# A change to a kernel

A Trainium2 kernel in raw Bass. Each change is traced through the code before it is run; then its result is given, and at the end why.

## The inputs

From the reference program:

~~~python
kernel_name = 'mk_early_fusion_embed_d1_tok_img1024_r4_98c23c'
~~~

The reference program's inputs, by name, type and shape:

~~~text
x: float32 [8, 3, 96, 96]
x_txt: int32 [8, 128]
mask_BS_i1_0: int32 [8, 128]
L0_tok_W: float32 [256, 768]
L0_tok_b: float32 [256]
L0_tok_cls_token: float32 [1, 1, 256]
L0_tok_pos_embedding: float32 [1, 37, 256]
L0_txt_token_W: float32 [30522, 256]
L0_txt_pos_W: float32 [128, 256]
L0_txt_type_W: float32 [2, 256]
L0_txt_ln_w: float32 [256]
L0_txt_ln_b: float32 [256]
L0_attn_Wq: float32 [256, 256]
L0_attn_bq: float32 [256]
L0_attn_Wk: float32 [256, 256]
L0_attn_bk: float32 [256]
L0_attn_Wv: float32 [256, 256]
L0_attn_bv: float32 [256]
L0_attn_Wo: float32 [256, 256]
L0_attn_bo: float32 [256]
L0_ffn_W1: float32 [4, 256, 1024]
L0_ffn_b1: float32 [4, 1024]
L0_ffn_W2: float32 [4, 1024, 256]
L0_ffn_b2: float32 [4, 256]
L0_ffn_Wg: float32 [256, 4]
L0_ffn_bg: float32 [4]
~~~

## The kernel

This version passes the check below. Parts that the changes do not touch are left out, as marked.

~~~python
import numpy as np
import concourse.bass as bass
from concourse import mybir
from contextlib import ExitStack
f32 = mybir.dt.float32
f16 = mybir.dt.float16
bf16 = mybir.dt.bfloat16
i32 = mybir.dt.int32
u32 = mybir.dt.uint32
ALU = mybir.AluOpType
ACT = mybir.ActivationFunctionType
AX = mybir.AxisListType
B, TXT, PATCHES = 8, 128, 36
IMG = PATCHES + 1
T = IMG + TXT
D, HEADS, HD = 256, 16, 16
ROT = HD // 2
PDIM = 768
FF, NE = 1024, 4
VOCAB = 30522
P = 128
K2 = D // P
KP = PDIM // P
KF = FF // P
GRP = 4
Q2 = T - P
QB = 64
QB0 = T - QB
IPB = 3
IT = -(-B // IPB)
TILES = B + IT
CAP = 14
assert CAP == (B * T + NE * (P - 1)) // P
NJ = CAP
NONE = 1 << 20
WS = 64.0
EPS = 1e-5
LNP = float(np.log(1024.0))
SC = 1.0 / np.sqrt(np.float32(HD))
TG = 4
CH = 3
HC2 = 8
PH = HEADS // K2
def img_rows(i):
    n = min(IPB, B - IPB * i)
    return n, n * IMG
class Steps:
    LEAD = 4
    def __init__(self, sem, names, by=1):
        self.sem, self.names, self.by = sem, list(names), by
        self.head = self.LEAD * len(self.names) * by
    def at(self, r, name=None):
        k = len(self.names) if name is None else self.names.index(name) + 1
        return r * (len(self.names) * self.by) + (k * self.by + self.head)
def program(nc, tok_tab, patches, w_patch, base_pos, base_add, pos_txt, ids, types, w_small, cols, rows_b,
            w_exp, c_f32, c_bits, out):
    ctx = ExitStack()
    with ctx:
        def sb(name, shape, dt):
            return ctx.enter_context(nc.sbuf_tensor(name, shape, dt))
        def sem(name):
            return ctx.enter_context(nc.semaphore(name))
        def steps(name, names, by=1):
            return Steps(sem(name), names.split(), by)
        cf = sb("cf", [P, CF_N], f32)
        ident = cf[:, CF["ident"]:CF["ident"] + P]
        cosw = cf[:, CF["cos"]:CF["cos"] + T]
        sinw = cf[:, CF["sin"]:CF["sin"] + T]
        fold = cf[:, CF["fold"]:CF["fold"] + QB]
        headmask = cf[:, CF["headmask"]:CF["headmask"] + GRP]
        rowid = cf[:, CF["rowid"]:CF["rowid"] + TILES]
        lanes = cf[:, CF["lanes"]:CF["lanes"] + P]
        order = cf[:, CF["order"]:CF["order"] + TILES * NE].rearrange("p (r e) -> p r e", r=TILES)
        jrow = cf[:, CF["jrow"]:CF["jrow"] + NJ]
        tile_no = cf[:, CF["tile_no"]:CF["tile_no"] + NJ]
        tile_rows = cf[:, CF["tile_rows"]:CF["tile_rows"] + NJ]
        cb = sb("cb", [P, CB_N], bf16)
        identb = cb[:, CB["ident"]:CB["ident"] + P]
        mask_a = cb[:, CB["mask_a"]:CB["mask_a"] + P]
        mask_b = cb[:, CB["mask_b"]:CB["mask_b"] + T]
        mask_t = cb[:, CB["mask_t"]:CB["mask_t"] + T]
        mask_t2 = cb[:, CB["mask_t2"]:CB["mask_t2"] + Q2]
        before = cb[:, CB["before"]:CB["before"] + P]
# ... lines 84 to 89 left out
        yo = [shared[:, (4 + i) * D:(5 + i) * D] for i in range(2)]
        res = shared[:, 6 * D:(6 + NJ) * D].rearrange("p (j n) -> p j n", j=NJ)
        wst = [shared[:, i * K2 * FF:(i + 1) * K2 * FF] for i in range(2)]
        kz = [shared[:, kz_at + i * HEADS * T // 2:kz_at + (i + 1) * HEADS * T // 2].bitcast(f16)
              .rearrange("p (h n) -> p h n", h=HEADS) for i in range(2)]
        wp = wst[0][:, 0:KP * D].rearrange("p (k n) -> p k n", k=KP)
        xp = wst[1][:, 0:KP * B * IMG].rearrange("p (k n) -> p k n", k=KP)
        wsm = shared[:, kz_at:kz_at + W_SMALL]
        wsh = sb("wsh", [P, W_SMALL], f16)
        wsl = sb("wsl", [P, W_SMALL], f16)
        def small(w, base, width):
            return w[:, base:base + K2 * width].rearrange("p (k n) -> p k n", k=K2)
        col = sb("col", [P, COLS], f32)
        bqk64 = sb("bqk64", [P, 4], f32)
        rb = sb("rb", [P, ROWS], f32)
        def row(name, n=1):
            return rb[:, RB[name]:RB[name] + n * D]
        WN = K2 * FF
        assert WN == KF * D and 2 * NE == B
        SEG = WN // P
        whl = sb("whl", [P, SEG, 2, 2 * NE * P], f16)
        ids_sb = sb("ids_sb", [P, B], i32)
        types_i = sb("types_i", [P, B], i32)
        types_f = sb("types_f", [P, B], f32)
        lnp = sb("lnp", [P, 1], f32)
        gelu_first = sb("gelu_first", [P, 1], f32)
        neghalf = sb("neghalf", [P, 4], f32)
        h_txt = sb("h_txt", [P, B, D], f32)
        h_img = sb("h_img", [P, IT, D], f32)
        base1 = sb("base1", [P, D], f32)
        base2 = sb("base2", [P, D], f32)
        x1 = sb("x1", [P, IT, D], f32)
        x1flat = x1[:, :, :].rearrange("p i n -> p (i n)")
        yn = x1flat[:, 0:K2 * T].rearrange("p (k n) -> p k n", k=K2)
        rden = x1flat[:, K2 * T:2 * K2 * T]
        xT = sb("xT", [P, 2, K2, B, T], f16)
# ... lines 126 to 193 left out
        gh = [o[:, 0:FF].rearrange("p (k n) -> p k n", k=KF) for o in old]
        gl = [o[:, FF:2 * FF].rearrange("p (k n) -> p k n", k=KF) for o in old]
        xs = [o[:, 2 * FF:2 * FF + 2 * D].rearrange("p (a k n) -> p a k n", a=2, k=K2) for o in old]
        gf = junk[:, :, :].rearrange("p e n -> p (e n)").rearrange("p (k n) -> p k n", k=KF)
        bank = [ctx.enter_context(nc.psum_tensor(f"bank{i}", [P, 512], f32)) for i in range(8)]
        bQ, bK, bV, bM, bS, bY = bank[0], bank[1], bank[2], bank[3:5], bank[5:7], bank[7]
        scr = [nc.dram_tensor(f"scr{i}", (2, 2, P // GRP, GRP, T), f16, kind="Internal").ap() for i in range(2)]
        tokrows = nc.dram_tensor("tokrows", (B * T, 2 * D), f32, kind="Internal").ap()
# ... lines 202 to 249 left out
        wlo = steps("wlo", "l0 l1")
        total_ps, rank_ps, rows_ps = sem("total_ps"), sem("rank_ps"), sem("rows_ps")
        sort = Steps(sem("sort"), SORT_STEPS)
        sort.head = 0
        gat = [sem(f"gat{i}") for i in range(2)]
        idg, ids_out = steps("idg", "c"), steps("ids_out", "c")
        hbs = steps("hbs", "b")
        xtp = steps("xtp", "t")
        xsh = steps("xsh", "h")
        xsl = steps("xsl", "l")
        l1 = steps("l1", "a b")
        gel = steps("gel", " ".join(f"g{i}" for i in range(KF)))
        gsp_h = steps("gsp_h", "a b")
        gsp_l = steps("gsp_l", "a b")
        l2 = steps("l2", "o")
        yok = steps("yok", "l o")
        osc = [sem(f"osc{i}") for i in range(2)]
        chunks = [("d0", 0, HC2), ("d1", HC2, HC2)] + [(f"c{c}", CH * c, min(CH, HEADS - CH * c))
                                                       for c in range(-(-HEADS // CH))]
        head_at = [K2 * j + PH * k + u for k in range(K2) for u in range(2) for j in range(P // 32)]
        LANES_A = 8
        SCR = 64
        STK = 64
        block = ctx.enter_context(nc.Block())
        @block.sync
        def _(sp):
            for i in range(2):
                sp.sem_inc(stk_in[i], STK * Steps.LEAD)
            for i in range(3):
                sp.sem_inc(store[i], 16 * Steps.LEAD)
            sp.dma_start(ids_sb[:, :], ids).then_inc(ld_ids, 16)
# ... lines 281 to 296 left out
            def w_load(n, par):
                sp.dma_start(wst[par], w_exp[bass.ds(n, 1), :, :].rearrange("e p n -> (e p) n")).then_inc(ld_w[par], 16)
            sp.wait_ge(emb_ps, 1)
            w_load(0, 0)
            w_load(1, 1)
            def unstack(b, par, half):
                sp.wait_ge(rope.sem, rope.at(b, "lo"))
                sp.sem_inc(spare, 1)
                sp.wait_ge(rope_hi.sem, rope_hi.at(b))
                sp.wait_ge(stk_in[par], STK * Steps.LEAD + half * STK)
                sp.sem_inc(spare, 1)
                for w in range(2):
                    for a in range(2):
                        sp.dma_start(scr[par][w, a].rearrange("p g n -> g p n"), parts[par][:, a, w, :])\
                            .then_inc(scr_w[par], 16)
            def stack(b, par, half):
                sp.wait_ge(scr_w[par], half * SCR + SCR)
                sp.wait_ge(sps.sem, sps.at(b - 2))
                sp.sem_inc(spare, 1)
                for a in range(2):
                    sp.dma_start(stk[par][64 * a:64 * a + 64, 0, :, :].rearrange("p g n -> p (g n)"),
                                 scr[par][0, a].rearrange("p g n -> p (g n)").unsqueeze(0)
                                 .to_broadcast([2, 32, GRP * T])).then_inc(stk_in[par], 16)
                    sp.dma_start(stk[par][64 * a:64 * a + 64, 1, :, :].rearrange("p g n -> p (g n)"),
                                 scr[par][1].rearrange("c p g n -> (c p) (g n)")).then_inc(stk_in[par], 16)
            def keep(b, buf):
                sp.wait_ge(fin[0].sem, fin[0].at(b, "x"))
                sp.sem_inc(spare, 1)
                sp.dma_start(tokrows[bass.ds(b * T + IMG, TXT), :], rows[buf][:, :]).then_inc(store[buf], 16)
            def keep_img(i):
                n, m = img_rows(i)
                sp.wait_ge(fin[1].sem, fin[1].at(i, "x"))
                for j in range(n):
                    sp.dma_start(tokrows[(IPB * i + j) * T:(IPB * i + j) * T + IMG, :],
                                 rows[2][j * IMG:(j + 1) * IMG, :]).then_inc(store[2], 16)
            def weights(t, par):
                sp.wait_ge(wlo.sem, wlo.at(t))
                sp.sem_inc(spare, 1)
                w_load(t + 2, par)
# ... lines 336 to 361 left out
        def _(pool):
# ... lines 363 to 365 left out
            for b in range(B):
                pool.indirect_dma_start(h_txt[:, b, :], None, tok_tab,
                                        bass.IndirectOffsetOnAxis(ids_sb[:, b:b + 1], 0)).then_inc(te_in[b // TG], 16)
            pool.memset(neghalf[:, :], -0.5)
            for i in range(2):
# ... lines 371 to 386 left out
            def group(x, g):
                return x[:, TG * g:TG * g + TG]
            def inverse_std_txt(u, g):
                st = (txt_a, txt_b)[u]
                pool.wait_ge(st.sem, st.at(g, "v"))
                pool.tensor_tensor(group(rs_txt[:, u, :], g), group(ve_txt[:, u, :], g), neghalf[:, 0:TG], ALU.pow)\
                    .then_inc(txt_rs[u].sem, 1)
            def bias_txt(g):
                pool.wait_ge(ld_ln, 16)
                pool.wait_ge(txt_w.sem, txt_w.at(g))
                h = group(h_txt[:, :, :], g)
                pool.tensor_tensor(h, h, row("ln_b").unsqueeze(1).to_broadcast([P, TG, D]), ALU.add)\
                    .then_inc(txt_bias.sem, 1)
# ... lines 400 to 405 left out
            def w_small_low(c):
                pool.wait_ge(wsplit_a, 2)
                pool.tensor_tensor(wsl[:, c], wsm[:, c], wsh[:, c], ALU.subtract).then_inc(wsplit_p, 1)
            inverse_std_txt(1, 0)
            w_small_low(slice(0, K2 * 4 * P))
# ... lines 411 to 418 left out
            for i in range(IT):
                n, m = img_rows(i)
                pool.tensor_tensor(h_img[0:m, i, :], h_img[0:m, i, :], row("bo")[0:m, :], ALU.add).then_inc(img_rs, 1)
            def image_columns(b):
                pool.wait_ge(yt_hi.sem, yt_hi.at(b))
                pool.wait_ge(yt_lo.sem, yt_lo.at(b))
                pool.tensor_copy(yTi[:, :, bass.ds(b, 1), :].rearrange("p a b n -> p a (b n)"),
                                 yT[:, :, :, 0:IMG].rearrange("p a k n -> p (a k) n")).then_inc(yti.sem, 1)
            def inverse_std(r, u):
                pool.wait_ge(fin[u].sem, fin[u].at(r, "m"))
                pool.sem_inc(spare, 1)
                pool.tensor_scalar(gve[u][:, :], gmv[u][:, 1:2], EPS, None, ALU.add).then_inc(fin_rs[u].sem, 1)
                pool.wait_ge(fin_rs[u].sem, fin_rs[u].at(r, "e"))
                pool.tensor_tensor(grs[u][:, :], gve[u][:, :], neghalf[:, 0:1], ALU.pow).then_inc(fin_rs[u].sem, 1)
            def w_low(n, par, k):
                c = k * WN // 2
                pool.wait_ge(w64.sem, w64.at(n, f"h{k}"))
                hi, lo = (whl[:, k * SEG // 2:(k + 1) * SEG // 2, a, bass.ds(n * P, P)] for a in range(2))
                pool.tensor_tensor(lo, wst[par][:, c:c + WN // 2].rearrange("p (s m) -> p s m", m=P), hi, ALU.subtract)\
                    .then_inc(wlo.sem, 1)
            def batch(t, par, prev=True, img=None):
                w_low(t, par, 0)
                w_low(t, par, 1)
                if img is not None:
                    inverse_std(img, 1)
                if prev:
                    image_columns(t - 1)
                    inverse_std(t - 1, 0)
            batch(0, 0, prev=False)
            with pool.Fori(0, 2) as i:
                batch(2 * i + 1, 1)
                batch(2 * i + 2, 0)
            batch(5, 1)
            batch(6, 0, img=0)
            batch(7, 1, img=1)
# ... lines 454 to 460 left out
            def gather(j, par):
                pool.tensor_copy(from_ids[par][:, :], from_rows[:, bass.ds(j, 1)]).then_inc(idg.sem, 1)
                pool.wait_ge(idg.sem, idg.at(j - 2))
                pool.sem_inc(spare, 1)
                pool.indirect_dma_start(xg[par][:, :], None, tokrows,
                                        bass.IndirectOffsetOnAxis(from_ids[par][:, :], 0)).then_inc(gat[par], 16)
            def scatter_out(j, par):
                pool.tensor_copy(to_ids[par][:, :], to_rows[:, bass.ds(j, 1)]).then_inc(ids_out.sem, 1)
                pool.wait_ge(ids_out.sem, ids_out.at(j))
                pool.wait_ge(yok.sem, yok.at(j))
                pool.sem_inc(spare, 1)
                pool.indirect_dma_start(out, bass.IndirectOffsetOnAxis(to_ids[par][:, :], 0),
                                        yo[par], None,
                                        bounds_check=B * T - 1, oob_is_err=False).then_inc(osc[par], 16)
            def gather_next(j, par):
                pool.wait_ge(xtp.sem, xtp.at(j - 2))
                pool.wait_ge(hbs.sem, hbs.at(j - 2))
                gather(j, par)
            for j in range(2):
                pool.indirect_dma_start(xg[j][:, :], None, tokrows,
                                        bass.IndirectOffsetOnAxis(from_rows[:, j:j + 1], 0)).then_inc(gat[j], 16)
            pool.wait_ge(sort.sem, sort.at(0, "to_rows"))
            for j in (2, 3):
# ... lines 484 to 497 left out
        def _(act):
            for s in (rope_hi, v_ok, nm_hi, ex, yt_hi, w64, gel):
                act.sem_inc(s.sem, s.head)
            def normalise_txt(u, g):
                act.wait_ge(txt_off[u].sem, txt_off[u].at(g))
                for k in range(TG):
                    b = TG * g + k
                    act.activation(h_txt[:, b, :] if u == 0 else x1t[g][:, k, :], h_txt[:, b, :], ACT.Identity,
                                   bias=off_txt[:, u, b:b + 1], scale=rs_txt[:, u, b:b + 1]).then_inc(txt_n[u].sem, 1)
            def transposed_txt(g):
                for q in range(TG // 2 * g, TG // 2 * (g + 1)):
                    act.wait_ge(tt_ps, q + 1)
                    act.activation(xT[:, 0, :, 2 * q:2 * q + 2, IMG:T],
                                   bank[3 + q][:, :].rearrange("p (k b n) -> p k b n", k=K2, b=2), ACT.Copy)\
                       .then_inc(tt_hi, 1)
            normalise_txt(0, 0)
            act.wait_ge(ld_small, 48)
            act.activation(wsm, wsm, ACT.Copy, scale=WS).then_inc(wsplit_a, 1)
            normalise_txt(0, 1)
            act.wait_ge(wsplit_a, 1)
            act.activation(wsh[:, :], wsm, ACT.Copy).then_inc(wsplit_a, 1)
            act.activation(bqk64[:, :], col[:, 0:4], ACT.Copy, scale=WS).then_inc(wsplit_a, 1)
            normalise_txt(1, 0)
            for i in range(IT):
# ... lines 522 to 528 left out
            def rope_high(b, par, half):
                act.wait_ge(rope.sem, rope.at(b, "rot"))
                if not isinstance(half, int) or half > 0:
                    act.wait_ge(scr_w[par], half * SCR)
                act.activation(parts[par][:, 0, :, :], rot[:, :, :], ACT.Copy).then_inc(rope_hi.sem, 1)
            def v_rows(b, par):
                act.wait_ge(qkv.sem, qkv.at(b, "v"))
                act.wait_ge(yps.sem, yps.at(b - 2))
                act.activation(vv[par][:, :, 0:HD], bV[:, 0:D].rearrange("p (h n) -> p h n", h=HEADS), ACT.Copy,
                               scale=1 / WS).then_inc(v_ok.sem, 1)
                act.activation(vv2[par][0:Q2, :, 0:HD], bV[0:Q2, D:2 * D].rearrange("p (h n) -> p h n", h=HEADS), ACT.Copy,
                               scale=1 / WS).then_inc(v_ok.sem, 1)
            def exps(b, n):
                name, h0, hn = chunks[n]
                act.wait_ge(sps.sem, sps.at(b, name))
                act.wait_ge(yps.sem, yps.at(b - 1))
                m, w, to = (Q2, Q2, pr2) if name[0] == "d" else (P, T, pr)
                act.activation(to[0:m, h0:h0 + hn, :], bS[n % 2][0:m, 0:hn * w].rearrange("p (h n) -> p h n", h=hn),
                               ACT.Exp, bias=lnp[0:m, :], scale=SC).then_inc(ex.sem, 1)
            def turned(b):
                act.wait_ge(ynorm.sem, ynorm.at(b))
                act.wait_ge(wops[0].sem, wops[0].at(b - 1))
                act.wait_ge(yti.sem, yti.at(b - 1))
                for k in range(K2):
                    act.activation(yT[:, 0, k, :], yn[:, k, :], ACT.Identity, bias=col[:, 4 + k:5 + k])\
                       .then_inc(yt_hi.sem, 1)
            def maxima(b, par):
                act.wait_ge(mps.sem, mps.at(b, "t"))
                act.wait_ge(sps.sem, sps.at(b - 2))
                act.activation(nm[par][0:HEADS, :], bM[0][0:HEADS, 0:T], ACT.Copy, scale=-1.0).then_inc(nm_hi.sem, 1)
            def w_scale(n, par, half, k):
                c = slice(k * WN // 2, (k + 1) * WN // 2)
                act.wait_ge(ld_w[par], half * 16 + 16)
                act.activation(wst[par][:, c], wst[par][:, c], ACT.Copy, scale=WS).then_inc(w64.sem, 1)
            def w_high(n, par, k):
                c = k * WN // 2
                act.wait_ge(w64.sem, w64.at(n, f"s{k}"))
                act.activation(whl[:, k * SEG // 2:(k + 1) * SEG // 2, 0, bass.ds(n * P, P)],
                               wst[par][:, c:c + WN // 2].rearrange("p (s m) -> p s m", m=P), ACT.Copy)\
                   .then_inc(w64.sem, 1)
            def batch(t, par, half, prev=True, ahead=2):
                exps(t, 0)
                exps(t, 1)
                if prev:
                    turned(t - 1)
                exps(t, 2)
                if ahead >= 1:
                    w_scale(t + 1, 1 - par, half, 0)
                exps(t, 3)
                if ahead == 2:
                    rope_high(t + 2, par, half + (1 - par))
                exps(t, 4)
                exps(t, 5)
                if ahead >= 1:
                    w_high(t + 1, 1 - par, 0)
                exps(t, 6)
                exps(t, 7)
                if ahead >= 1:
                    maxima(t + 1, 1 - par)
                    w_scale(t + 1, 1 - par, half, 1)
                    w_high(t + 1, 1 - par, 1)
                if ahead == 2:
                    v_rows(t + 2, par)
# ... lines 592 to 610 left out
            def gelus(j):
                e = act.value_load(expert_of[0:1, bass.ds(j, 1)], min_val=0, max_val=NE - 1)
                for n in range(KF):
                    if n % 4 == 0:
                        half = "ab"[n // 4]
                        act.wait_ge(l1.sem, l1.at(j, half))
                        act.wait_ge(gsp_l.sem, gsp_l.at(j - 1, half))
                    act.activation(gf[:, n, :], bank[1 + n // 4][:, (n % 4) * P:(n % 4 + 1) * P], ACT.Gelu,
                                   bias=col[:, bass.ds(e * KF + (6 + n), 1)], scale=1 / WS).then_inc(gel.sem, 1)
            act.wait_ge(sort.sem, sort.at(0, "expert_of"))
            gelus(0)
# ... lines 622 to 626 left out
        def _(dve):
# ... lines 628 to 631 left out
            def group(x, g):
                return x[:, TG * g:TG * g + TG]
            def over_tiles(x):
                return x.unsqueeze(1).to_broadcast([P, TG, D])
# ... lines 636 to 649 left out
            def embed_txt(g):
                dve.wait_ge(te_in[g], 16 * TG)
                for k in range(TG):
                    b = TG * g + k
                    v.scalar_tensor_tensor(h_txt[:, b, :], typd[:, :], types_f[:, b:b + 1], h_txt[:, b, :],
                                           ALU.mult, ALU.add).then_inc(txt_a.sem, 1)
                dve.wait_ge(txt_a.sem, txt_a.at(g, f"e{TG - 1}"))
                h = group(h_txt[:, :, :], g)
                v.tensor_tensor(h, h, over_tiles(ptype[:, :]), ALU.add).then_inc(txt_a.sem, 1)
            def offset_txt(u, g):
                dve.wait_ge(txt_rs[u].sem, txt_rs[u].at(g))
                v.scalar_tensor_tensor(group(off_txt[:, u, :], g), group(mv_txt[:, u, :, 0], g), -1.0,
                                       group(rs_txt[:, u, :], g), ALU.mult, ALU.mult).then_inc(txt_off[u].sem, 1)
            def weigh_txt(g):
                dve.wait_ge(ld_ln, 16)
                dve.wait_ge(txt_n[0].sem, txt_n[0].at(g))
                h = group(h_txt[:, :, :], g)
                v.tensor_tensor(h, h, over_tiles(row("ln_w")), ALU.mult).then_inc(txt_w.sem, 1)
            def transposed_txt(g):
                for q in range(TG // 2 * g, TG // 2 * (g + 1)):
                    dve.wait_ge(tt_hi, q + 1)
                    x = xT[:, :, :, 2 * q:2 * q + 2, IMG:T]
                    v.tensor_tensor(x[:, 1], bank[3 + q][:, :].rearrange("p (k b n) -> p k b n", k=K2, b=2), x[:, 0],
                                    ALU.subtract).then_inc(tt_lo, 1)
# ... lines 674 to 733 left out
            def rope_low(b, par, half):
                dve.wait_ge(rope_hi.sem, rope_hi.at(b))
                if not isinstance(half, int) or half > 0:
                    dve.wait_ge(scr_w[par], half * SCR)
                v.tensor_tensor(parts[par][:, 1, :, :], rot[:, :, :], parts[par][:, 0, :, :], ALU.subtract)\
                 .then_inc(rope.sem, 1)
            def spread(b, par, half):
                dve.wait_ge(stk_in[par], STK * (Steps.LEAD + 1) + half * STK)
                dve.wait_ge(sps.sem, sps.at(b - 2))
                kv = kz[par][:, :, :].rearrange("p (g h) n -> p g h n", g=GRP)
                for h in range(GRP):
                    v.tensor_scalar(kv[:, :, h, :], stk[par][:, 1, :, :], headmask[:, h:h + 1], None, ALU.mult)\
                     .then_inc(kz_ok.sem, 1)
# ... lines 747 to 760 left out
            def maxima_low(b, par):
                dve.wait_ge(nm_hi.sem, nm_hi.at(b))
                dve.wait_ge(sps.sem, sps.at(b - 2))
                v.scalar_tensor_tensor(nm[par][32:32 + HEADS, :], bM[0][0:HEADS, 0:T], -1.0, nm[par][0:HEADS, :],
                                       ALU.mult, ALU.subtract).then_inc(nm_lo.sem, 1)
            def normalise(b):
                dve.wait_ge(yps.sem, yps.at(b))
                v.reciprocal(rden, bK[:, 0:K2 * T]).then_inc(ynorm.sem, 1)
                dve.wait_ge(ynorm.sem, ynorm.at(b, "r"))
                v.tensor_tensor(yn.rearrange("p k n -> p (k n)"), bY[:, 0:K2 * T], rden, ALU.mult)\
                 .then_inc(ynorm.sem, 1)
            def turned(b):
                dve.wait_ge(yt_hi.sem, yt_hi.at(b))
                for k in range(K2):
                    v.scalar_tensor_tensor(yT[:, 1, k, :], yn[:, k, :], col[:, 4 + k:5 + k], yT[:, 0, k, :],
                                           ALU.add, ALU.subtract).then_inc(yt_lo.sem, 1)
            def residual_rows(r, u, buf, bk, kept, residual, m=P):
                dve.wait_ge(wops[u].sem, wops[u].at(r))
                dve.wait_ge(store[buf], kept)
                hr = rows[buf][0:m, D:2 * D]
                v.scalar_tensor_tensor(hr, bk[0:m, 0:D], 1 / WS, residual, ALU.mult, ALU.add).then_inc(fin[u].sem, 1)
            def statistics(r, u, buf, m=P):
                hr = rows[buf][0:m, D:2 * D]
                dve.wait_ge(fin[u].sem, fin[u].at(r, "h"))
                dve.sem_inc(spare, 1)
                v.bn_stats(g6[u][0:m, :], hr).then_inc(fin[u].sem, 1)
                dve.wait_ge(fin[u].sem, fin[u].at(r, "s"))
                dve.wait_ge(fin_rs[u].sem, fin_rs[u].at(r - 1))
                dve.sem_inc(spare, 1)
                v.bn_aggr(gmv[u][0:m, :], g6[u][0:m, :]).then_inc(fin[u].sem, 1)
# ... lines 791 to 806 left out
            def text_rows(b):
                return h_txt[:, bass.ds(b, 1), :].rearrange("p b n -> p (b n)")
            L = Steps.LEAD
            def batch(t, par, half, before, prev=True, ahead=2, img=None):
                if prev:
                    normalise(t - 1)
                if ahead == 2:
                    rotate(t + 2, 0)
                if img is not None:
                    m = img_rows(img)[1]
                    residual_rows(img, 1, 2, bQ, 16 * (L + IPB * img), h_img[0:m, img, :], m)
                    statistics(img, 1, 2, m)
                if prev:
                    turned(t - 1)
                if ahead >= 1:
                    spread(t + 1, 1 - par, before + 1)
                if ahead == 2:
                    rotate(t + 2, 1)
                if img is not None:
                    gate(img, 1, 2, B + img, img_rows(img)[1])
                if ahead >= 1:
                    maxima(t + 1, 0)
                if prev:
                    residual_rows(t - 1, 0, 1 - par, bQ, 16 * L + before * 16, text_rows(t - 1))
                    statistics(t - 1, 0, 1 - par)
                if ahead >= 1:
                    maxima(t + 1, 1)
                if ahead == 2:
                    rope_low(t + 2, par, half + 1)
                if ahead >= 1:
                    maxima(t + 1, 2)
                if ahead >= 1:
                    maxima(t + 1, 3)
                if prev:
                    gate(t - 1, 0, 1 - par, t - 1, parts=(0,))
                if ahead >= 1:
                    maxima_low(t + 1, 1 - par)
                if prev:
                    gate(t - 1, 0, 1 - par, t - 1, parts=(1,))
# ... lines 846 to 878 left out
            def link(ins, name):
                ins.then_inc(sort.sem, 1)
                dve.wait_ge(sort.sem, sort.at(0, name))
            def over_e(x):
                return x.unsqueeze(2).to_broadcast([P, TILES, NE])
            def over_r(x, n):
                return x.unsqueeze(1).to_broadcast([P, TILES, n])
# ... lines 886 to 913 left out
            v.tensor_tensor(id_in_tile[:, :, :], in_tile[:, :, :], rowid.unsqueeze(2).to_broadcast([P, TILES, NJ]),
                            ALU.mult).then_inc(sort.sem, 1)
            for r0, r1 in ((0, LANES_A), (LANES_A, TILES)):
                v.tensor_tensor(in_lane[:, r0:r1, :], lanes.unsqueeze(1).to_broadcast([P, r1 - r0, P]),
# ... lines 918 to 924 left out
            link(v.tensor_reduce(expert_f[:, 0:NJ], behind[:, :, :].rearrange("p e j -> p j e"), AX.X, ALU.add), "expert")
# ... lines 926 to 933 left out
            def expert_x(j, par):
                dve.wait_ge(xtp.sem, xtp.at(j))
                dve.wait_ge(l1.sem, l1.at(j - 2))
                xt = bank[0][:, 0:D].rearrange("p (k n) -> p k n", k=K2)
                v.tensor_copy(xs[par][:, 0, :, :], xt).then_inc(xsh.sem, 1)
                dve.wait_ge(xsh.sem, xsh.at(j))
                v.tensor_tensor(xs[par][:, 1, :, :], xt, xs[par][:, 0, :, :], ALU.subtract).then_inc(xsl.sem, 1)
            def start(j, par, half):
                e = dve.value_load(expert_of[0:1, bass.ds(j, 1)], min_val=0, max_val=NE - 1)
                dve.wait_ge(gat[par], 16 + 16 * half)
                hj = res[:, bass.ds(j, 1), :].rearrange("p j n -> p (j n)")
                v.tensor_tensor(hj, xg[par][:, D:2 * D], rb[:, bass.ds(e * D + RB["b2"], D)], ALU.add).then_inc(hbs.sem, 1)
            def split(j, par):
                for n, half in enumerate("ab"):
                    s = slice(4 * n, 4 * n + 4)
                    dve.wait_ge(gel.sem, gel.at(j, f"g{4 * n + 3}"))
                    dve.wait_ge(l2.sem, l2.at(j - 2))
                    v.tensor_copy(gh[par][:, s, :], gf[:, s, :]).then_inc(gsp_h.sem, 1)
                    dve.wait_ge(gsp_h.sem, gsp_h.at(j, half))
                    v.tensor_tensor(gl[par][:, s, :], gf[:, s, :], gh[par][:, s, :], ALU.subtract).then_inc(gsp_l.sem, 1)
            def result(j, par, half):
                dve.wait_ge(l2.sem, l2.at(j))
                dve.wait_ge(hbs.sem, hbs.at(j))
                if not isinstance(half, int) or half > 0:
                    dve.wait_ge(osc[par], half * 16)
                hj = res[:, bass.ds(j, 1), :].rearrange("p j n -> p (j n)")
                o = bank[5 + par][:, 0:2 * D].rearrange("p (s a m) -> p s a m", s=2, a=2)
                h2, y2 = (x.rearrange("p (s m) -> p s m", s=2) for x in (hj, yo[par]))
                v.scalar_tensor_tensor(h2, o[:, :, 1, :], 1 / WS, h2, ALU.mult, ALU.add).then_inc(yok.sem, 1)
                dve.wait_ge(yok.sem, yok.at(j, "l"))
                v.scalar_tensor_tensor(y2, o[:, :, 0, :], 1 / WS, h2, ALU.mult, ALU.add).then_inc(yok.sem, 1)
            expert_x(0, 0)
            start(0, 0, 0)
            expert_x(1, 1)
            start(1, 1, 0)
            split(0, 0)
            with dve.Fori(0, NJ // 2 - 1) as i:
                for par in (1, 0):
                    j = 2 * i + (2 - par)
                    expert_x(j + 1, 1 - par)
                    split(j, par)
                    start(j + 1, 1 - par, i + 1)
                    result(j - 1, 1 - par, i)
            split(NJ - 1, 1)
            result(NJ - 2, 0, NJ // 2 - 1)
            result(NJ - 1, 1, NJ // 2 - 1)
        @block.tensor
        def _(pe):
# ... lines 982 to 984 left out
            for k in range(KP):
                pe.wait_ge(ld_x[k // 2], 32)
                for i in range(IT):
                    n, m = img_rows(i)
                    last = mm(bank[i][0:m, 0:D], xp[:, k, IPB * i * IMG:IPB * i * IMG + m], wp[:, k, :],
                              start=k == 0, stop=k == KP - 1)
            last.then_inc(emb_ps, 1)
            pe.wait_ge(ld_c, 16)
            for i in range(IT):
                n, m = img_rows(i)
                pe.wait_ge(img, 3 * IT + 3 + i)
                for k in range(K2):
                    last = nc.tensor.transpose(bank[i][:, k * m:(k + 1) * m], x1[0:m, i, k * P:(k + 1) * P],
                                               ident[0:m, 0:m])
                last.then_inc(xt_ps, 1)
            def transpose_txt(g):
                for q in range(TG // 2):
                    for b in range(2):
                        at = 2 * q + b
                        pe.wait_ge(txt_n[1].sem, txt_n[1].at(g, f"n{at}"))
                        for k in range(K2):
                            last = nc.tensor.transpose(bank[3 + TG // 2 * g + q][:, (2 * k + b) * P:(2 * k + b + 1) * P],
                                                       x1t[g][:, at, k * P:(k + 1) * P], ident)
                    last.then_inc(tt_ps, 1)
            qkh, qkl = small(wsh, 0, 4 * P), small(wsl, 0, 4 * P)
            vwh, vwl = small(wsh, K2 * 4 * P, D), small(wsl, K2 * 4 * P, D)
            owh, owl = small(wsh, K2 * (4 * P + D), D), small(wsl, K2 * (4 * P + D), D)
            def project(b, a):
# ... lines 1013 to 1020 left out
                for eo in range(2):
                    m = 2 * a + eo
                    for k in range(K2):
                        for c, (w, x) in enumerate(((qkh, xh), (qkl, xh), (qkh, xl))):
                            last = mm(bk[:, eo * T:(eo + 1) * T], w[:, k, m * P:(m + 1) * P], x[k],
                                      start=k == 0 and c == 0, stop=k == K2 - 1 and c == 2)
                last.then_inc(qkv.sem, 1)
            def project_v(b):
                pe.wait_ge(v_ok.sem, v_ok.at(b - 1))
                for s in range(2):
                    o = bV[:, 0:D] if s == 0 else bV[0:Q2, D:2 * D]
                    for k in range(K2):
                        for c, (a, w) in enumerate(((0, vwh), (0, vwl), (1, vwh))):
                            x = xT[:, a, k, bass.ds(b, 1), (0 if s == 0 else P):(P if s == 0 else T)]\
                                .rearrange("p b n -> p (b n)")
                            last = mm(o, x, w[:, k, :], start=k == 0 and c == 0, stop=k == K2 - 1 and c == 2)
                last.then_inc(qkv.sem, 1)
            def maxima(b, par, g, pairs=(bM,)):
                pe.wait_ge(kz_ok.sem, kz_ok.at(b))
# ... lines 1040 to 1051 left out
                for u in range(2):
                    last = mm(bM[1][QB * u:QB * u + QB, 0:2 * T], stk[par][:, 0, g, QB0:T],
                              kz[par][:, GRP * g + 2 * u:GRP * g + 2 * u + 2, :], start=False, stop=True,
                              skip_group_check=True)
                last.then_inc(mps.sem, 1)
            def maxima_rows(b):
                pe.wait_ge(mx.sem, mx.at(b, "w1"))
                mm(bM[0][0:HEADS, 0:P], mx_a[:, :], ident, start=True, stop=True)
                mm(bM[0][0:HEADS, P:T], mx_w[:, :, :, :].rearrange("p g u e -> p (g u e)"), fold[:, QB - Q2:QB],
                   start=True, stop=True).then_inc(mps.sem, 1)
# ... lines 1062 to 1090 left out
                def pair(x, h):
                    return x[:, HD * (h % 2):HD * (h % 2) + 2 * HD]
                def padded(x, h):
                    at = 2 * HD * h - HD * (h % 2)
                    return x[:, :, :].rearrange("p h n -> p (h n)")[:, at:at + 2 * HD]
# ... lines 1096 to 1105 left out
            def output(bk, u, at, m=P):
                for k in range(K2):
                    for c, (a, w) in enumerate(((0, owh), (0, owl), (1, owh))):
                        last = mm(bk[0:m, 0:D], at(a, k), w[:, k, :], start=k == 0 and c == 0, stop=k == K2 - 1 and c == 2)
                last.then_inc(wops[u].sem, 1)
            def text_output(b, ahead, img=None):
                pe.wait_ge(yt_lo.sem, yt_lo.at(b))
                if ahead == 2:
                    pe.wait_ge(rope.sem, rope.at(b + 3, "qo"))
                if img is not None:
                    pe.wait_ge(fin[1].sem, fin[1].at(img, "h"))
                pe.wait_ge(fin[0].sem, fin[0].at(b - 1, "h"))
                output(bQ, 0, lambda a, k: yT[:, a, k, IMG:T])
            def image_output(i, bk):
                n, m = img_rows(i)
                pe.wait_ge(yti.sem, yti.at(IPB * i + n - 1))
                output(bk, 1, lambda a, k: yTi[:, K2 * a + k, IPB * i:IPB * i + n, :].rearrange("p b n -> p (b n)"), m)
            def batch(t, par, prev=True, ahead=2, img=None):
                scores(t, par, 0)
                scores(t, par, 1)
                if ahead == 2:
                    project(t + 2, 0)
                if img is not None:
                    pe.wait_ge(fin[0].sem, fin[0].at(t - 2, "h"))
                    image_output(img, bQ)
                scores(t, par, 2)
                if ahead == 2:
                    project(t + 2, 1)
                scores(t, par, 3)
                if prev:
                    text_output(t - 1, ahead, img)
                for g in range(GRP):
                    if ahead >= 1:
                        maxima(t + 1, 1 - par, g)
                    scores(t, par, 4 + g)
                    products(t, par, 2 + g, ahead)
                if ahead >= 1:
                    maxima_rows(t + 1)
                if ahead == 2:
                    project_v(t + 2)
                products(t, par, 6, ahead)
                products(t, par, 7, ahead)
# ... lines 1148 to 1176 left out
            for r in range(TILES):
                last = mm(bM[0][:, 0:NE], onesb, choice[:, r, :], start=r == 0, stop=r == TILES - 1)
            last.then_inc(total_ps, 1)
            ch = chosen[:, :, :].rearrange("p r e -> p (r e)")
            for back in range(TILES):
                at = (TILES - 1 - back) * NE
                last = mm(bM[1][:, 0:TILES * NE], onesb if back else before, ch[:, at:at + TILES * NE],
                          start=back == 0, stop=back == TILES - 1)
            last.then_inc(rank_ps, 1)
            pe.wait_ge(sort.sem, sort.at(0, "lanes_a"))
            for r in range(TILES):
                if r == LANES_A:
                    pe.wait_ge(sort.sem, sort.at(0, "lanes_b"))
                last = mm(bM[0][:, 0:NJ], in_lane[:, r, :], id_in_tile[:, r, :], start=r == 0, stop=r == TILES - 1)
            last.then_inc(rows_ps, 1)
            def expert_x(j, par, half):
                pe.wait_ge(gat[par], 16 + 16 * half)
                pe.wait_ge(xsl.sem, xsl.at(j - 1))
                for k in range(K2):
                    last = nc.tensor.transpose(bank[0][:, k * P:(k + 1) * P], xg[par][:, k * P:(k + 1) * P], ident)
                last.then_inc(xtp.sem, 1)
            def first(j, par, e):
                pe.wait_ge(xsl.sem, xsl.at(j))
                for n in range(KF):
                    if n % 4 == 0:
                        pe.wait_ge(gel.sem, gel.at(j - 1, f"g{n + 3}"))
                    for k in range(K2):
                        hi, lo = (whl[:, k * KF + n, a, 0:NE * P][:, bass.ds(e, P)] for a in range(2))
                        o = bank[1 + n // 4][:, (n % 4) * P:(n % 4 + 1) * P]
                        mm(o, hi, xs[par][:, 0, k, :], start=k == 0, stop=False)
                        mm(o, hi, xs[par][:, 1, k, :], start=False, stop=False)
                        last = mm(o, lo, xs[par][:, 0, k, :], start=False, stop=k == K2 - 1)
                    if n % 4 == 3:
                        last.then_inc(l1.sem, 1)
            def second(j, par, e):
                pe.wait_ge(yok.sem, yok.at(j - 2))
                o = bank[5 + par][:, 0:2 * D].rearrange("p (s a m) -> p s a m", s=K2, a=2)
                for n in range(KF):
                    if n % 4 == 0:
                        pe.wait_ge(gsp_l.sem, gsp_l.at(j, "ab"[n // 4]))
                    w = whl[:, K2 * n:K2 * n + K2, :, NE * P:2 * NE * P][:, :, :, bass.ds(e, P)]
                    mm(o, gh[par][:, n, :], w, start=n == 0, stop=False, skip_group_check=True)
                    last = mm(o[:, :, 0, :], gl[par][:, n, :], w[:, :, 0, :], start=False, stop=n == KF - 1,
                              skip_group_check=True)
                last.then_inc(l2.sem, 1)
            pe.wait_ge(sort.sem, sort.at(0, "packed"))
            pe.wait_ge(wlo.sem, wlo.at(B - 1))
            expert_x(0, 0, 0)
            expert_x(1, 1, 0)
            assert NE == 4 and NE ** (NJ // 2) <= 1 << 24
            words = [pe.value_load(packed[0:1, w:w + 1], min_val=0, max_val=NE ** (NJ // 2) - 1) for w in range(2)]
            def weights_of(j):
                return pe.snap(((words[j // (NJ // 2)] >> (2 * (j % (NJ // 2)))) & (NE - 1)) * P)
            e = weights_of(0)
            first(0, 0, e)
            for j in range(1, NJ):
                former, e = e, weights_of(j)
                if j + 1 < NJ:
                    expert_x(j + 1, (j + 1) % 2, (j + 1) // 2)
                first(j, j % 2, e)
                second(j - 1, (j - 1) % 2, former)
            second(NJ - 1, (NJ - 1) % 2, e)
SORT_STEPS = ("gmax is_max order pmax choice begun ntiles first1 first2 first3 places chosen "
              "place from_tile tile lane in_tile id_in_tile lanes_a lanes_b rows_g from_rows "
              "behind expert expert_of powers sum packed empty rows to_rows").split()
def layout(parts):
    at, n = {}, 0
    for name, width in parts:
        at[name] = n
        n += width
    return at, n
CF, CF_N = layout([("ident", P), ("cos", T), ("sin", T), ("fold", QB), ("headmask", GRP), ("rowid", TILES),
                   ("lanes", P), ("order", TILES * NE), ("jrow", NJ), ("powers", NJ // 2), ("tile_no", NJ), ("tile_rows", NJ)])
CB, CB_N = layout([("ident", P), ("mask_a", P), ("mask_b", T), ("mask_t", T), ("mask_t2", Q2), ("before", P),
                   ("ones", P), ("sel", HEADS)])
RB, ROWS = layout([("type0", D), ("type1", D), ("ln_w", D), ("ln_b", D), ("bo", D), ("wg", NE * D), ("b2", NE * D),
                   ("bg", NE)])
W_SMALL = K2 * (4 * P + 2 * D)
COLS = 4 + K2 + NE * KF
# ... lines 1256 to 1292 left out
def kernel(x, x_txt, mask_BS_i1_0, L0_tok_W, L0_tok_b, L0_tok_cls_token, L0_tok_pos_embedding, L0_txt_token_W,
# ... lines 1294 to 1299 left out
    def blocks(w):
        return np.ascontiguousarray(w.reshape(-1, P, w.shape[1]).transpose(1, 0, 2))
# ... lines 1302 to 1305 left out
    add = np.concatenate([a["L0_tok_cls_token"][0], np.tile(a["L0_tok_b"][None], (PATCHES, 1))])
    def even_odd(w):
        w = w.reshape(HEADS, ROT, 2, -1)
        return [w[:, :, j].reshape(P, -1) for j in range(2)]
# ... lines 1310 to 1317 left out
    arrays = {
        "tok_tab": a["L0_txt_token_W"], "patches": blocks(pt), "w_patch": blocks(a["L0_tok_W"].T),
        "base_pos": np.tile(pos, (IPB, 1)), "base_add": np.tile(add, (IPB, 1)), "pos_txt": a["L0_txt_pos_W"],
# ... lines 1321 to 1326 left out
    aps = {k: nc.dram_tensor(k, v.shape, mybir.dt.from_np(v.dtype), kind="ExternalInput").ap()
           for k, v in arrays.items()}
    out = nc.dram_tensor("out", (B * T, D), f32, kind="ExternalOutput").ap()
# ... lines 1330 to 1333 left out
~~~

## The check

Each version is built for the chip and then run in the instruction-level simulator with its race detector on. The run must end, and the outputs must be finite and agree with the reference within bounds. A version can fail by a data race, a semaphore race, a deadlock, NaN or inf, wrong values, a read of memory that it has not written, or a refusal by the build. The simulator fills memory that was never written with NaN and refuses most reads of bytes that still belong to an earlier tile. The race detector takes semaphore waits and drains, with what follows from them, as order. Queue order serves between TensorE's matmuls and transposes, except in the row-tile case below; on another engine it does not order a compute instruction's write after an earlier compute instruction's read, whatever the distance. It also counts as data races, when nothing orders them, two engines on one PSUM bank and 32-partition quadrant, reads included; two matmuls from different row tiles of one tiling mode into one bank and quadrant; and two Pool instructions in which different Q7 cores both read or both write the same 16 partitions, the cores being counted from each operand's start partition. A wait on an engine's compute instruction covers its earlier compute instructions. Most reads of SBUF or PSUM bytes last written under another tensor's name are refused, padding included.

## Change 1, to the kernel above

~~~diff
--- before.py
+++ after.py
@@ -62,6 +62,15 @@
             return ctx.enter_context(nc.semaphore(name))
         def steps(name, names, by=1):
             return Steps(sem(name), names.split(), by)
+        WN = K2 * FF
+        assert WN == KF * D and 2 * NE == B
+        SEG = WN // P
+        whl_at = -(-nc.sbuf_base // 32) * 32
+        whl = sb("whl", [P, SEG, 2, 2 * NE * P], f16)
+        seg = [[nc.alloc_sbuf_tensor_at(f"seg{s}_{a}", [P, 2 * NE * P], f16, offset=whl_at + (2 * s + a) * 2 * NE * P * 2)
+                for a in range(2)] for s in range(SEG)]
+        later = [nc.alloc_sbuf_tensor_at(f"later{n}", [P, K2, 2, 2 * NE * P], f16,
+                                         offset=whl_at + 2 * K2 * n * 2 * NE * P * 2) for n in range(KF)]
         cf = sb("cf", [P, CF_N], f32)
         ident = cf[:, CF["ident"]:CF["ident"] + P]
         cosw = cf[:, CF["cos"]:CF["cos"] + T]
@@ -104,10 +113,6 @@
         rb = sb("rb", [P, ROWS], f32)
         def row(name, n=1):
             return rb[:, RB[name]:RB[name] + n * D]
-        WN = K2 * FF
-        assert WN == KF * D and 2 * NE == B
-        SEG = WN // P
-        whl = sb("whl", [P, SEG, 2, 2 * NE * P], f16)
         ids_sb = sb("ids_sb", [P, B], i32)
         types_i = sb("types_i", [P, B], i32)
         types_f = sb("types_f", [P, B], f32)
@@ -1201,7 +1206,7 @@
                     if n % 4 == 0:
                         pe.wait_ge(gel.sem, gel.at(j - 1, f"g{n + 3}"))
                     for k in range(K2):
-                        hi, lo = (whl[:, k * KF + n, a, 0:NE * P][:, bass.ds(e, P)] for a in range(2))
+                        hi, lo = (seg[k * KF + n][a][:, bass.ds(e, P)] for a in range(2))
                         o = bank[1 + n // 4][:, (n % 4) * P:(n % 4 + 1) * P]
                         mm(o, hi, xs[par][:, 0, k, :], start=k == 0, stop=False)
                         mm(o, hi, xs[par][:, 1, k, :], start=False, stop=False)
@@ -1209,12 +1214,13 @@
                     if n % 4 == 3:
                         last.then_inc(l1.sem, 1)
             def second(j, par, e):
+                e_second = pe.snap(e + NE * P)
                 pe.wait_ge(yok.sem, yok.at(j - 2))
                 o = bank[5 + par][:, 0:2 * D].rearrange("p (s a m) -> p s a m", s=K2, a=2)
                 for n in range(KF):
                     if n % 4 == 0:
                         pe.wait_ge(gsp_l.sem, gsp_l.at(j, "ab"[n // 4]))
-                    w = whl[:, K2 * n:K2 * n + K2, :, NE * P:2 * NE * P][:, :, :, bass.ds(e, P)]
+                    w = later[n][:, :, :, bass.ds(e_second, P)]
                     mm(o, gh[par][:, n, :], w, start=n == 0, stop=False, skip_group_check=True)
                     last = mm(o[:, :, 0, :], gl[par][:, n, :], w[:, :, 0, :], start=False, stop=n == KF - 1,
                               skip_group_check=True)
~~~

### Trace

1. Hunks in order.
   - Hunk 1 moves `WN`, `SEG` and the `whl` allocation ahead of `cf`. It computes `whl_at` from `nc.sbuf_base` and allocates 32 tensors `seg{s}_{a}` and 8 tensors `later{n}` at fixed offsets.
   - Hunk 2 removes the old `whl` lines.
   - Hunk 3 makes `first` take `hi, lo` from `seg[k * KF + n][a]`.
   - Hunk 4 adds `e_second = pe.snap(e + NE * P)`, and `second` now reads `later[n]`.
   - No semaphore or PSUM bank changes.

2. Hunk 1, sizes. K2 = 2, FF = 1024, WN = 2048, SEG = 16, NE*P = 512. `whl` is 16 × 2 × 1024 f16, which is 65536 bytes per partition. Each `seg` is 1024 × 2 = 2048 bytes, and 32 of them cover 65536. Each `later` is 2 × 2 × 1024 × 2 = 8192 bytes, and 8 cover 65536. The new names overlay `whl` and need no extra room if the fixed-offset call reserves none. The total changes at most by padding from the reordering.

3. Is the base right? `whl_at = -(-nc.sbuf_base // 32) * 32` is taken immediately before `sb("whl", ...)`, so it equals the start of `whl` if the allocator rounds to 32 bytes from `sbuf_base`. The printed lines do not show the allocator. An offset that is a multiple of 32 is legal for f16: the Trainium skill's SBUF page asks only that an operand start at a multiple of its element size.

4. Hunk 3, addresses.
   - Trip k=0, n=0: the old start was `whl[:, 0, a, e]`, byte a*2048 + 2e. The new start is `seg[0][a]` at offset a*2048, plus 2e. They are equal.
   - Middle trip k=1, n=3: the segment is 11. The old start is (22+a)*2048, and the new offset is (2*11+a)*2048. They are equal.
   - Last trip k=1, n=7: the segment is 15, offset (30+a)*2048, and a=1 ends at 65536.
   - `e` is expert*128, at most 384, so e + 128 is at most 512 inside a width of 1024.

5. Hunk 4, addresses. For n=0, `later[0]` starts at 0. For n=3, it starts at 2*2*3*2048 = 24576, which is segment 6, the old `K2 * n`. For n=7, it starts at 57344 and ends at 65536. `e_second` runs from 512 to 896, so the slice ends at 1024 at most. The old form sliced 512:1024 first and then added `e`, so the columns are the same. The shape [P, 2, 2, 128] still pairs with `o` as (s, a, m). `pe.snap` supplies a value computed from `e`, and it precedes a wait that it does not depend on.

6. Ordering. Is the expert read ordered after the weight writes? `pe.wait_ge(wlo.sem, wlo.at(B - 1))` stands before `expert_x(0, 0, 0)`. Each `w_low` first waits for `w64.at(n, f"h{k}")`, so this one wait covers both the high and low halves of all eight loads. Order is closed by that line, on addresses that did not move relative to one another.

7. Who writes the bytes under the new names? There are two printed writers. ScalarE: `act.activation(whl[:, k * SEG // 2:(k + 1) * SEG // 2, 0, bass.ds(n * P, P)], ...)`. Pool: `pool.tensor_tensor(lo, ...)`, with `lo` drawn from `whl[:, k * SEG // 2:(k + 1) * SEG // 2, a, bass.ds(n * P, P)]`. The diff touches neither, so both still store under the name `whl`.

8. The readers are `seg0_0`, `seg0_1` and so on in `first`, and `later0` to `later7` in `second`. No printed or changed line writes under `seg` or `later`. For `first(0, 0, e)`, k=0, n=0, `hi = seg[0][0][:, bass.ds(e, P)]` reads 256 bytes per partition that were last stored under `whl`. The stated check refuses most reads of bytes last written under another tensor's name. The physical address is right and the semaphore order is right, but ownership is not. Could a left-out line write `seg`? The names are created by this diff, and no hunk adds a write, so none can.

9. Remaining places. `mm(o, lo, ...)` from `seg[0][1]` has the same fault, and `second(0, 0, ...)` with `later[0]` meets it later. The moving shape in `second` is 2×2×128 = 512 fp32 columns, one bank, as the Trainium skill's PSUM page requires. No new write is added.

10. Weighing. Addresses, bounds, shapes and waits all hold. A refusal of overlapping allocations by the builder is possible but not shown by any printed line. The name mismatch stands on every schedule. The forecast is that the build goes through and the run is refused at the first matmul of `first(0, 0, e)`, where `seg0_0` (or whichever segment is read first) holds data written as `whl`.

Verdict before the run: it reads memory that it has not written, or goes out of bounds (chance of passing: 10 in 100).

### Result

The version read memory that it had not written, or went out of bounds.

~~~text
RuntimeError: Attempt to read data for sbuf tensor seg0_0_49 (id: 7) accessed memory that's potentially conflicting with
  - whl (line 60, 
~~~

## Why change 1 failed

Another version passed the same check. Against the failing version (the hunks that bear on the fault; 3 others are left out):

~~~diff
--- before.py
+++ after.py
@@ -62,15 +62,6 @@
             return ctx.enter_context(nc.semaphore(name))
         def steps(name, names, by=1):
             return Steps(sem(name), names.split(), by)
-        WN = K2 * FF
-        assert WN == KF * D and 2 * NE == B
-        SEG = WN // P
-        whl_at = -(-nc.sbuf_base // 32) * 32
-        whl = sb("whl", [P, SEG, 2, 2 * NE * P], f16)
-        seg = [[nc.alloc_sbuf_tensor_at(f"seg{s}_{a}", [P, 2 * NE * P], f16, offset=whl_at + (2 * s + a) * 2 * NE * P * 2)
-                for a in range(2)] for s in range(SEG)]
-        later = [nc.alloc_sbuf_tensor_at(f"later{n}", [P, K2, 2, 2 * NE * P], f16,
-                                         offset=whl_at + 2 * K2 * n * 2 * NE * P * 2) for n in range(KF)]
         cf = sb("cf", [P, CF_N], f32)
         ident = cf[:, CF["ident"]:CF["ident"] + P]
         cosw = cf[:, CF["cos"]:CF["cos"] + T]
@@ -113,6 +104,10 @@
         rb = sb("rb", [P, ROWS], f32)
         def row(name, n=1):
             return rb[:, RB[name]:RB[name] + n * D]
+        WN = K2 * FF
+        assert WN == KF * D and 2 * NE == B
+        HN = WN // 2
+        wh, wl = ([sb(f"{n}{k}", [P, 2 * NE * HN], f16) for k in range(2)] for n in ("wh", "wl"))
         ids_sb = sb("ids_sb", [P, B], i32)
         types_i = sb("types_i", [P, B], i32)
         types_f = sb("types_f", [P, B], f32)
@@ -436,11 +431,9 @@
                 pool.wait_ge(fin_rs[u].sem, fin_rs[u].at(r, "e"))
                 pool.tensor_tensor(grs[u][:, :], gve[u][:, :], neghalf[:, 0:1], ALU.pow).then_inc(fin_rs[u].sem, 1)
             def w_low(n, par, k):
-                c = k * WN // 2
                 pool.wait_ge(w64.sem, w64.at(n, f"h{k}"))
-                hi, lo = (whl[:, k * SEG // 2:(k + 1) * SEG // 2, a, bass.ds(n * P, P)] for a in range(2))
-                pool.tensor_tensor(lo, wst[par][:, c:c + WN // 2].rearrange("p (s m) -> p s m", m=P), hi, ALU.subtract)\
-                    .then_inc(wlo.sem, 1)
+                pool.tensor_tensor(wl[k][:, bass.ds(n * HN, HN)], wst[par][:, k * HN:(k + 1) * HN],
+                                   wh[k][:, bass.ds(n * HN, HN)], ALU.subtract).then_inc(wlo.sem, 1)
             def batch(t, par, prev=True, img=None):
                 w_low(t, par, 0)
                 w_low(t, par, 1)
@@ -566,10 +559,8 @@
                 act.wait_ge(ld_w[par], half * 16 + 16)
                 act.activation(wst[par][:, c], wst[par][:, c], ACT.Copy, scale=WS).then_inc(w64.sem, 1)
             def w_high(n, par, k):
-                c = k * WN // 2
                 act.wait_ge(w64.sem, w64.at(n, f"s{k}"))
-                act.activation(whl[:, k * SEG // 2:(k + 1) * SEG // 2, 0, bass.ds(n * P, P)],
-                               wst[par][:, c:c + WN // 2].rearrange("p (s m) -> p s m", m=P), ACT.Copy)\
+                act.activation(wh[k][:, bass.ds(n * HN, HN)], wst[par][:, k * HN:(k + 1) * HN], ACT.Copy)\
                    .then_inc(w64.sem, 1)
             def batch(t, par, half, prev=True, ahead=2):
                 exps(t, 0)
@@ -1205,25 +1192,25 @@
                 for n in range(KF):
                     if n % 4 == 0:
                         pe.wait_ge(gel.sem, gel.at(j - 1, f"g{n + 3}"))
+                    at = e * HN + n * P
+                    o = bank[1 + n // 4][:, (n % 4) * P:(n % 4 + 1) * P]
                     for k in range(K2):
-                        hi, lo = (seg[k * KF + n][a][:, bass.ds(e, P)] for a in range(2))
-                        o = bank[1 + n // 4][:, (n % 4) * P:(n % 4 + 1) * P]
-                        mm(o, hi, xs[par][:, 0, k, :], start=k == 0, stop=False)
-                        mm(o, hi, xs[par][:, 1, k, :], start=False, stop=False)
-                        last = mm(o, lo, xs[par][:, 0, k, :], start=False, stop=k == K2 - 1)
+                        mm(o, wh[k][:, bass.ds(at, P)], xs[par][:, 0, k, :], start=k == 0, stop=False)
+                        mm(o, wh[k][:, bass.ds(at, P)], xs[par][:, 1, k, :], start=False, stop=False)
+                        last = mm(o, wl[k][:, bass.ds(at, P)], xs[par][:, 0, k, :], start=False, stop=k == K2 - 1)
                     if n % 4 == 3:
                         last.then_inc(l1.sem, 1)
             def second(j, par, e):
-                e_second = pe.snap(e + NE * P)
                 pe.wait_ge(yok.sem, yok.at(j - 2))
-                o = bank[5 + par][:, 0:2 * D].rearrange("p (s a m) -> p s a m", s=K2, a=2)
+                o = bank[5 + par][:, 0:D]
                 for n in range(KF):
                     if n % 4 == 0:
                         pe.wait_ge(gsp_l.sem, gsp_l.at(j, "ab"[n // 4]))
-                    w = later[n][:, :, :, bass.ds(e_second, P)]
-                    mm(o, gh[par][:, n, :], w, start=n == 0, stop=False, skip_group_check=True)
-                    last = mm(o[:, :, 0, :], gl[par][:, n, :], w[:, :, 0, :], start=False, stop=n == KF - 1,
-                              skip_group_check=True)
+                    k, c = divmod(n, KF // 2)
+                    at = e * HN + (NE * HN + c * D)
+                    mm(o, gh[par][:, n, :], wh[k][:, bass.ds(at, D)], start=n == 0, stop=False)
+                    mm(o, gl[par][:, n, :], wh[k][:, bass.ds(at, D)], start=False, stop=False)
+                    last = mm(o, gh[par][:, n, :], wl[k][:, bass.ds(at, D)], start=False, stop=n == KF - 1)
                 last.then_inc(l2.sem, 1)
             pe.wait_ge(sort.sem, sort.at(0, "packed"))
             pe.wait_ge(wlo.sem, wlo.at(B - 1))
~~~

`first` reads `seg[k * KF + n][a][:, bass.ds(e, P)]`, but nothing in the change writes under a `seg` name. The halves of the weights are still stored as `whl[:, k * SEG // 2:(k + 1) * SEG // 2, ...]`, by ScalarE in `w_high` and Pool in `w_low`. `alloc_sbuf_tensor_at` lays `seg0_0` over bytes of `whl`. The first matmul of `first(0, 0, e)`, with k = 0 and n = 0, therefore reads bytes last written as `whl`, and the message names exactly that pair. The deciding rule is the check's: most reads of bytes last written under another tensor's name are refused, and this matmul's is one. `later[n]` in `second` has the same defect, not run. The original kernel read `whl` by its own name.

The repair drops the overlays, allocates `wh` and `wl`, and both writes and reads them under those names with `bass.ds(n * HN, HN)` and `bass.ds(at, ...)`. That removes the alias itself.

On a chip the names do not exist: the Trainium skill's SBUF page says an operand is one start address with step and count pairs. `pe.wait_ge(wlo.sem, wlo.at(B - 1))` orders the stores first. If `whl_at` equals the real base of `whl`, which rests on unprinted allocator rounding, the bytes read would be right and only the checker objects. That is not run.

The trace in hindsight. The forecast was right. Step 8 decided it, on the writers listed in step 7: `seg[0][0]` is read with no write under its name, and the message names `seg0_0` and `whl`. Recounted: 16 × 2 × 1024 × 2 = 65536 bytes; segment 11 at (22+a)*2048; `later[3]` at 24576 and `later[7]` at 57344, ending at 65536; `e_second` from 512 to 896.

Step 3 rested on a guess about how the allocator rounds. The result shows only that `seg0_0` overlaps `whl`, not that the bases are equal. Step 10's doubt about a builder refusal is settled: the run reached a read. The `later` fault of step 9 was not reached, and the passing version has no `later` at all.

To carry over. When a change reads existing SBUF bytes through new fixed-offset tensors, check that the writers store under those same names; equal addresses and correct waits do not satisfy this checker.
